# One transformer layer: token gather, attention with null keys, mixture of experts

A Trainium2 kernel in raw Bass, and a series of changes to it. Each change is traced through the code, then its result is given.

For each batch row, Pool gathers table rows into `h`, and VectorE adds a bias and normalises them. Attention then runs in a loop over pairs of heads: TensorE projects and transposes through PSUM banks, ScalarE and VectorE move the results to SBUF, and the head outputs are added back into `h`. After a third normalisation, TensorE computes gate logits in bank 2, VectorE picks two experts per token, and the experts plus a shared one accumulate into `h`, which SP stores. The engines run separate instruction streams ordered by named semaphores, many of whose thresholds grow with the batch or pair index. VectorE's `chain` semaphore orders its own dependent steps and is cleared at phase ends.

## The inputs

The reference program's inputs, by name, type and shape:

~~~text
x: int32 [2, 2048]
L0_tok_weight: float32 [256, 50257]
L0_tok_bias: float32 [256]
L0_attn_norm_g: float32 [256]
L0_attn_norm_b: float32 [256]
L0_attn_Wq: float32 [256, 1024]
L0_attn_Wkv: float32 [256, 2048]
L0_attn_q_scale: float32 [64]
L0_attn_k_scale: float32 [64]
L0_attn_null_kv: float32 [16, 4, 64]
L0_attn_Wout: float32 [1024, 256]
L0_ffn_gate_w: float32 [8, 256]
L0_ffn_lb_bias: float32 [8]
L0_ffn_w1: float32 [8, 256, 256]
L0_ffn_w2: float32 [8, 256, 256]
L0_ffn_cfc: float32 [256, 256]
L0_ffn_cproj: float32 [256, 256]
~~~

## The kernel

This version passes the check below. Parts that the changes do not touch are left out, as marked.

~~~python
import concourse.bass as bass
from concourse import mybir
from contextlib import ExitStack
def lm_tower_kernel(nc, x, table, tok_bias, norm_g, norm_b, Wq, Wkv, q_scale, k_scale, null_kv, Wout,
                    gate_w, lb_bias, w1, w2, cfc, cproj, out):
    fp32, fp16, bf16 = mybir.dt.float32, mybir.dt.float16, mybir.dt.bfloat16
    i32, u32 = mybir.dt.int32, mybir.dt.uint32
    ALU = mybir.AluOpType
    ACT = mybir.ActivationFunctionType
    AX = mybir.AxisListType
    NB, N = x.shape
    V, D = table.shape
    DH = q_scale.shape[0]
    H = Wq.shape[1] // DH
    NN = null_kv.shape[1] // 2
    E, HF = w1.shape[0], w1.shape[2]
    C = D // 128
    FC = HF // 128
    T = N // 128
    G = 4
    GW = G * 128
    NG = T // G
    NP = H // 2
    PG = T // 2
    EA = E + 1
    UNITS = sum((it // G) + 1 for it in range(T))
    BLKS = sum(1 + G * (ig + 1) for ig in range(NG))
    start = 2.0 ** -0.5
    SLOPE = [start * start ** i for i in range(H)]
    QK_SCALE = 8.0
    LN_EPS = 1e-5
    NEG = -1e30
    ROW_A, ROW_B = 64, 96
    ctx = ExitStack()
    with ctx:
        def sb(name, shape, dt=fp32):
            return ctx.enter_context(nc.sbuf_tensor(name, shape, dt))
        def sem(name):
            return ctx.enter_context(nc.semaphore(name))
# ... lines 40 to 105 left out
        ot = sb("ot", [128, 2, GW])
        lg = sb("lg", [128, T, E])
        lgb = sb("lgb", [128, T, E])
        top = sb("top", [128, T, 8])
        topi = sb("topi", [128, T, 8], u32)
        topf = sb("topf", [128, T, 8])
        oh0 = sb("oh0", [128, T, E])
        oh1 = sb("oh1", [128, T, E])
        sig = sb("sig", [128, T, E])
        wsum = sb("wsum", [128, T])
        wmoe = sb("wmoe", [128, T, EA])
        relu = halves[:, 0:N].rearrange("p (z f n) -> p z f n", z=2, f=FC)
        hid = halves[:, N:2 * N].rearrange("p (z f n) -> p z f n", z=2, f=FC)
        ps = ctx.enter_context(nc.psum_tensor("ps", [128, 8, 512], fp32))
        def bank(b):
            return ps[:, b, :]
        def bank16(b):
            return ps[:, b, :].bitcast(fp16)
        c_par = sem("c_par")
        e_par = sem("e_par")
        c_pool = sem("c_pool")
        c_act = sem("c_act")
        c_dve = sem("c_dve")
        c_pe = sem("c_pe")
        chain = sem("chain")
        chain_a = sem("chain_a")
        idx_in = sem("idx_in")
        var_ready = sem("var_ready")
        var_eps = sem("var_eps")
        rstd_ready = sem("rstd_ready")
        ssq_ready = sem("ssq_ready")
        nsq_ready = sem("nsq_ready")
        rnorm_ready = sem("rnorm_ready")
        gathered = [sem(f"gathered{i}") for i in range(NG)]
        x_ready = sem("x_ready")
        xt_ready = sem("xt_ready")
        xt_out = sem("xt_out")
        wqkv_in = sem("wqkv_in")
        wo_in = sem("wo_in")
        proj_done = sem("proj_done")
        sq_ready = sem("sq_ready")
        v_read = sem("v_read")
        qk_read = sem("qk_read")
        scaled = sem("scaled")
        hi_ready = sem("hi_ready")
        blk_ready = sem("blk_ready")
        tr_done = sem("tr_done")
        ta_done = sem("ta_done")
        tb_done = sem("tb_done")
        null_ready = sem("null_ready")
# ... lines 156 to 169 left out
        y_ready = sem("y_ready")
        yt_ready = sem("yt_ready")
        yt_out = sem("yt_out")
        gate_ready = sem("gate_ready")
        lg_ready = sem("lg_ready")
        ex_ready = sem("ex_ready")
        h1_ready = sem("h1_ready")
        relu_ready = sem("relu_ready")
        hid_ready = sem("hid_ready")
        h2_ready = sem("h2_ready")
        h2_added = sem("h2_added")
        stored = sem("stored")
        waited = sem("waited")
        NPAR = 11
        def blocks():
            for ig in range(NG):
                yield ig, None
                for jt in range(G * (ig + 1)):
                    yield ig, jt
        def first_col(ig, jt):
            return 0 if jt is None else 128 * max(jt - G * ig, 0)
        def apart(eng):
            eng.sem_inc(waited, 1)
        block = ctx.enter_context(nc.Block())
        @block.sync
        def _(sp):
            sp.dma_start(bias_bc[:, :], tok_bias.partition_broadcast(128)).then_inc(c_par, 16)
            with nc.allow_non_contiguous_dma(reason="small parameter columns"):
                sp.dma_start(g_col[:, :], norm_g.rearrange("(c p) -> p c", p=128)).then_inc(c_par, 16)
                sp.dma_start(b_col[:, :], norm_b.rearrange("(c p) -> p c", p=128)).then_inc(c_par, 16)
            for j in range(4):
                sp.dma_start(scl_bc[:, j, :], (q_scale if j < 2 else k_scale).partition_broadcast(128)).then_inc(c_par, 16)
            sp.dma_start(lb_bc[:, :], lb_bias.partition_broadcast(128)).then_inc(c_par, 16)
            sp.dma_start(gw[:, :, :], gate_w.rearrange("(c p) e -> p c e", p=128)).then_inc(c_par, 16)
            nkv = null_kv.rearrange("h (n t) d -> (h n) t d", t=2)
            sp.dma_start(null_k[:, :], nkv[:, 0, :]).then_inc(c_par, 16)
            sp.dma_start(null_v[:, :, 0:DH], null_kv.rearrange("h (n t) d -> n h t d", t=2)[:, :, 1, :]).then_inc(c_par, 16)
            wq_v = Wq.rearrange("(c p) (n m) -> p c n m", p=128, m=128)
            wkv_v = Wkv.rearrange("(c p) (z n m) -> p c z n m", p=128, m=128, z=2)
            wo_v = Wout.rearrange("(n p) d -> n p d", p=128)
            def load_experts():
                sp.dma_start(w1s[:, 0:E, :, :], w1.rearrange("e (c p) f -> p e c f", p=128)).then_inc(e_par, 16)
                sp.dma_start(w2s[:, 0:E, :, :], w2.rearrange("e (c p) d -> p e c d", p=128)).then_inc(e_par, 16)
                sp.dma_start(w1s[:, E, :, :], cfc.rearrange("(c p) f -> p c f", p=128)).then_inc(e_par, 16)
                sp.dma_start(w2s[:, E, :, :], cproj.rearrange("(c p) d -> p c d", p=128)).then_inc(e_par, 16)
            load_experts()
            with sp.Fori(0, NB) as b:
                for i in range(NG):
                    sp.wait_ge(gathered[i], b * 16 * G)
                with nc.allow_non_contiguous_dma(reason="token numbers"):
                    sp.dma_start(idx[:, :], x.rearrange("b (t p) -> b p t", p=128)[b, :, :]).then_inc(idx_in, 16)
                with sp.Fori(0, NP) as p:
                    t = b * NP + p
                    sp.wait_ge(proj_done, t * PG)
                    sp.dma_start(wqkv[:, :, 0, :], wq_v[:, :, p, :]).then_inc(wqkv_in, 16)
                    sp.dma_start(wqkv[:, :, 1, :], wkv_v[:, :, 0, p, :]).then_inc(wqkv_in, 16)
                    sp.dma_start(wqkv[:, :, 2, :], wkv_v[:, :, 1, p, :]).then_inc(wqkv_in, 16)
                    sp.wait_ge(w_ready, t * 2 * NG)
                    sp.dma_start(wo[:, :], wo_v[p, :, :]).then_inc(wo_in, 16)
                sp.wait_ge(h2_added, (b + 1) * EA * T // 2)
                sp.dma_start(out.rearrange("b (t p) d -> b p t d", p=128)[b, :, :, :], h[:, :, :]).then_inc(stored, 16)
            sp.wait_ge(stored, 16 * NB)
        @block.gpsimd
        def _(pool):
            n = [0]
            def made(ins):
                n[0] += 1
                ins.then_inc(c_pool, 1)
                pool.wait_ge(c_pool, n[0])
            def done():
                pool.wait_ge(c_pool, n[0])
            for m, v in ((ident, 0.0), (mask_a, 0.0), (mask_b, 0.0), (ones16, 1.0), (kb, 0.0), (qb, 0.0),
                         (aug, 0.0), (mx, NEG), (null_kb, 0.0), (minus_half, -0.5),
                         (eps, LN_EPS)):
                made(pool.memset(m[:], v))
            for i in range(H):
                made(pool.memset(slopes[:, i:i + 1], SLOPE[i]))
            made(pool.memset(vt[:, :, :, DH:DH + 1], 1.0))
            made(pool.memset(null_v[:, :, DH:DH + 1], 1.0))
            made(pool.memset(wmoe[:, :, E:E + 1], 1.0))
            done()
# ... lines 251 to 266 left out
            done()
            made(pool.tensor_tensor(btab[:, :, :], key_pos[:, 0:T].unsqueeze(1).to_broadcast([128, H, T]),
                                    slopes[:, :].unsqueeze(2).to_broadcast([128, H, T]), ALU.mult))
            made(pool.tensor_tensor(btab_null[:, :, :], null_pos[:, :].unsqueeze(1).to_broadcast([NN, H, NG]),
                                    slopes[0:NN, :].unsqueeze(2).to_broadcast([NN, H, NG]), ALU.mult))
            made(pool.tensor_tensor(shift0[:, :, :], group_pos[:, :].unsqueeze(1).to_broadcast([128, H, T]),
                                    slopes[:, :].unsqueeze(2).to_broadcast([128, H, T]), ALU.mult))
            made(pool.tensor_copy(ident16[:, :], ident[:, :]))
            made(pool.tensor_copy(identb[:, :], ident[:, :]))
            pool.wait_ge(c_par, 16 * NPAR)
            made(pool.tensor_scalar(scl_bc[:, 2:4, :], scl_bc[:, 2:4, :], QK_SCALE, None, ALU.mult))
            made(pool.tensor_tensor(null_sq[:, :], null_k[:, :], null_k[:, :], ALU.mult))
            done()
            POOL_CONSTS[0] = n[0]
            pool.wait_ge(c_dve, 1)
            pool.tensor_scalar(null_n[:, :], null_n[:, :], 1e-24, None, ALU.max).then_inc(c_pool, 1)
            pool.wait_ge(c_pool, n[0] + 1)
            pool.tensor_tensor(null_n[:, :], null_n[:, :], minus_half[0:H * NN, 0:1], ALU.pow).then_inc(c_pool, 1)
            def inverse_root(k):
                pool.wait_ge(var_ready, k + 1)
                pool.tensor_tensor(var[:, :], mv[:, :, 1], eps[:, :], ALU.add).then_inc(var_eps, 1)
                pool.wait_ge(var_eps, k + 1)
                pool.tensor_tensor(rstd[:, :], var[:, :], minus_half[:, :], ALU.pow).then_inc(rstd_ready, 1)
            with pool.Fori(0, NB) as b:
                pool.wait_ge(idx_in, 16 * (b + 1))
                pool.wait_ge(stored, 16 * b)
                apart(pool)
                for u in range(T):
                    pool.indirect_dma_start(h[:, u, :], None, table[:, :],
                                            bass.IndirectOffsetOnAxis(ap=idx[:, u:u + 1], axis=0),
                                            bounds_check=V - 1, oob_is_err=False).then_inc(gathered[u // G], 16)
                inverse_root(b * 3)
                inverse_root(b * 3 + 1)
                with pool.Fori(0, NP) as p:
                    t = b * NP + p
                    def inverse_norm(g):
                        pool.wait_ge(ssq_ready, t * PG + g + 1)
                        apart(pool)
                        pool.tensor_scalar(nsq[:, :], ssq[:, :], 1e-24, None, ALU.max).then_inc(nsq_ready, 1)
                        pool.wait_ge(nsq_ready, t * PG + g + 1)
                        pool.tensor_tensor(rnorm[:, :], nsq[:, :], minus_half[:, 0:8], ALU.pow).then_inc(rnorm_ready, 1)
                    for g in range(PG):
                        inverse_norm(g)
# ... lines 310 to 314 left out
                        nc.gpsimd.tensor_tensor(tqs[:, g % 2, :].rearrange("p (u n) -> p u n", u=2),
                                                tqk[:, g % 2, :].rearrange("p (u n) -> p u n", u=2),
                                                scl_bc[:, :, :].rearrange("p a d -> p (a d)").unsqueeze(1).to_broadcast([128, 2, 4 * DH]),
                                                ALU.mult).then_inc(scaled, 1)
                inverse_root(b * 3 + 2)
        @block.scalar
        def _(act):
            na = [0]
            def link(ins):
                na[0] += 1
                ins.then_inc(chain_a, 1)
                act.wait_ge(chain_a, na[0])
# ... lines 327 to 330 left out
            with act.Fori(0, NB) as b:
# ... lines 332 to 339 left out
                with act.Fori(0, NP) as p:
                    t = b * NP + p
                    def square(g):
                        act.wait_ge(proj_done, t * PG + g + 1)
                        act.wait_ge(qk_read, t * PG + (g - 1 if g >= 2 else 0))
                        nc.scalar.activation(sq[:, g % 2, :], bank((5, 0)[g % 2]), ACT.Square).then_inc(sq_ready, 1)
                        nc.scalar.activation(vt[:, 2 * g:2 * g + 2, :, 0:DH],
                                             bank((7, 1)[g % 2])[:, 0:256].rearrange("p (u a d) -> p u a d", u=2, a=2),
                                             ACT.Copy).then_inc(v_read, 1)
                    def high(g):
                        act.wait_ge(scaled, t * PG + g + 1)
                        act.wait_ge(tr_done, t * PG + (g - 1 if g >= 2 else 0))
                        for z in range(2):
                            last = nc.scalar.activation(
                                blk[:, g % 2, :, z, :, z, :],
                                tqs[:, g % 2, :].rearrange("p (u z a d) -> p u z a d", u=2, z=2, a=2)[:, :, z, :, :], ACT.Copy)
                        last.then_inc(hi_ready, 1)
                    def evac(g):
                        act.wait_ge(tr_done, t * PG + g + 1)
                        nc.scalar.activation(qk_a[:, :, :, g * 256:g * 256 + 256],
                                             bank16((6, 2)[g % 2]).rearrange("p (z a n) -> p z a n", z=2, a=2),
                                             ACT.Copy).then_inc(ta_done, 1)
                    for g in range(PG + 2):
                        if g < PG:
# ... lines 364 to 399 left out
                for u in range(T):
                    act.wait_ge(yt_ready, b * T + u + 1)
                    nc.scalar.activation(xT[:, :, u * 128:u * 128 + 128],
                                         bank(u % 2)[:, 0:C * 128].rearrange("p (c n) -> p c n", c=C), ACT.Copy).then_inc(yt_out, 1)
                act.wait_ge(lg_ready, b + 1)
                nc.scalar.activation(sig[:, :, :], lg[:, :, :], ACT.Exp, scale=-1.0).then_inc(ex_ready, 1)
                m = 0
                for e in range(EA):
# ... lines 408 to 414 left out
        def _(dve):
            nd = [0]
            def link(ins):
                nd[0] += 1
                ins.then_inc(chain, 1)
                dve.wait_ge(chain, nd[0])
            dve.wait_ge(c_pool, POOL_CONSTS[0])
            nc.vector.tensor_reduce(null_n[:, :], null_sq[:, :], AX.X, ALU.add).then_inc(c_dve, 1)
            dve.wait_ge(c_pool, POOL_CONSTS[0] + 2)
            link(nc.vector.tensor_scalar(null_k[:, :], null_k[:, :], null_n[:, 0:1], None, ALU.mult))
            link(nc.vector.tensor_tensor(null_k[:, :], null_k[:, :], scl_bc[0:H * NN, 2, :], ALU.mult))
            link(nc.vector.tensor_copy(null_blk[:, 1, :], null_k[:, :]))
            link(nc.vector.tensor_tensor(null_blk[:, 0, :], null_k[:, :], null_blk[:, 1, :], ALU.subtract))
            nc.vector.tensor_copy(topf[:, 0, :], iota8[:, :]).then_inc(c_dve, 1)
            dve.wait_ge(c_dve, 2)
            apart(dve)
            dve.sem_clear(chain)
            def step(ins):
                nd[0] += 1
                ins.then_inc(chain, 1)
                return nd[0]
            def norm_stats(k, rows):
                got = [step(nc.vector.bn_stats(stats[:, u, :], rows[:, u, :])) for u in range(T)]
                for u in range(T):
                    dve.wait_ge(chain, got[u])
                    last = nc.vector.bn_aggr(mv[:, u, :], stats[:, u, :])
                last.then_inc(var_ready, 1)
                dve.wait_ge(rstd_ready, k + 1)
            with dve.Fori(0, NB) as b:
                nd[0] = 0
                for u in range(T):
                    if u % G == 0:
                        dve.wait_ge(gathered[u // G], (b + 1) * 16 * G)
                    step(nc.vector.tensor_tensor(h[:, u, :], h[:, u, :], bias_bc[:, :], ALU.add))
                dve.wait_ge(chain, nd[0])
                norm_stats(b * 3, h)
                for u in range(T):
                    step(nc.vector.tensor_scalar(xs[:, u, :], h[:, u, :], mv[:, u, 0:1], rstd[:, u:u + 1], ALU.subtract, ALU.mult))
                dve.wait_ge(chain, nd[0])
                norm_stats(b * 3 + 1, xs)
                for u in range(T):
                    dve.wait_ge(xt_ready, b * T + (u - 1 if u >= 2 else 0))
                    nc.vector.tensor_scalar(xn[:, u % 2, :], xs[:, u, :], mv[:, u, 0:1], rstd[:, u:u + 1],
                                            ALU.subtract, ALU.mult).then_inc(x_ready, 1)
                apart(dve)
                dve.sem_clear(chain)
                with dve.Fori(0, NP) as p:
                    t = b * NP + p
                    nd[0] = 0
                    def norms(g):
                        dve.wait_ge(sq_ready, t * PG + g + 1)
                        nc.vector.tensor_reduce(ssq[:, :], sq[:, g % 2, :].rearrange("p (a d) -> p a d", d=DH),
                                                AX.X, ALU.add).then_inc(ssq_ready, 1)
                        dve.wait_ge(rnorm_ready, t * PG + g + 1)
                        dve.wait_ge(scaled, t * PG + (g - 1 if g >= 2 else 0))
                        nc.vector.tensor_tensor(tqk[:, g % 2, :].rearrange("p (a d) -> p a d", d=DH),
                                                bank((5, 0)[g % 2]).rearrange("p (a d) -> p a d", d=DH),
                                                rnorm[:, :].unsqueeze(2).to_broadcast([128, 8, DH]), ALU.mult).then_inc(qk_read, 1)
                    def low(g):
                        dve.wait_ge(hi_ready, t * PG + g + 1)
                        for z in range(2):
                            last = nc.vector.tensor_tensor(
                                blk[:, g % 2, :, z, :, 1 - z, :],
                                tqs[:, g % 2, :].rearrange("p (u z a d) -> p u z a d", u=2, z=2, a=2)[:, :, z, :, :],
                                blk[:, g % 2, :, z, :, z, :], ALU.subtract)
                        last.then_inc(blk_ready, 1)
                    def evac(g):
                        dve.wait_ge(ta_done, t * PG + g + 1)
                        src = bank16((6, 2)[g % 2]).rearrange("p (z a n) -> p z a n", z=2, a=2)
                        nc.vector.tensor_copy(qb[0:64, :, g * 256:g * 256 + 256], src[0:64, 0, :, :])
                        nc.vector.tensor_copy(kb[0:64, :, g * 256:g * 256 + 256], src[64:128, 1, :, :]).then_inc(tb_done, 1)
                    for g in range(PG + 2):
                        if g < PG:
                            norms(g)
                        if 1 <= g <= PG:
                            low(g - 1)
                        if g >= 2:
                            evac(g - 2)
                    for hd in range(2):
                        nc.vector.tensor_scalar(qb[ROW_A:ROW_A + 1, hd, :], ones16[ROW_A:ROW_A + 1, :],
                                                slopes[ROW_A:ROW_A + 1, bass.ds(2 * p + hd, 1)], None, ALU.mult).then_inc(slope_row, 1)
                    k = 0
                    for hd in range(2):
# ... lines 498 to 507 left out
                        dve.wait_ge(a_read, t * 2 * (UNITS + 1) + k)
                        link(nc.vector.tensor_reduce(rowmax[:, :], mx[:, :, :], AX.X, ALU.max))
                        nc.vector.tensor_tensor(aug[:, hd, :, 32:33].rearrange("p u n -> p (u n)"), shift0[:, 2 * p + hd, :],
                                                rowmax[:, :], ALU.subtract).then_inc(aug_ready, 1)
                        dve.wait_ge(aug_ready, 2 * t + hd + 1)
                    m = 0
                    for hd in range(2):
                        for ig in range(NG):
                            m += 1 + G * (ig + 1)
                            dve.wait_ge(pv_done, t * 2 * BLKS + m)
                            o = bank(4 + ig % 2).rearrange("p (s d) -> p s d", s=G)
                            link(nc.vector.reciprocal(rec[:, :], o[:, :, DH]))
                            nc.vector.tensor_tensor(op[:, G * ig:G * ig + G, hd, :], o[:, :, 0:DH],
                                                    rec[:, :].unsqueeze(2).to_broadcast([128, G, DH]), ALU.mult).then_inc(o_read, 1)
                            dve.wait_ge(o_read, t * 2 * NG + hd * NG + ig + 1)
                    for k in range(2 * NG):
                        dve.wait_ge(w_ready, t * 2 * NG + k + 1)
                        hh = h[:, 2 * k:2 * k + 2, :].rearrange("p u d -> p (u d)")
                        nc.vector.tensor_tensor(hh, bank(6 + k % 2), hh, ALU.add).then_inc(w_added, 1)
                    dve.wait_ge(w_added, t * 2 * NG + 2 * NG)
                    apart(dve)
                    dve.sem_clear(chain)
                nd[0] = 0
                norm_stats(b * 3 + 2, h)
                for u in range(T):
                    nc.vector.tensor_scalar(xs[:, u, :], h[:, u, :], mv[:, u, 0:1], rstd[:, u:u + 1],
                                            ALU.subtract, ALU.mult).then_inc(y_ready, 1)
                dve.wait_ge(gate_ready, b + 1)
                logit = bank(2)[:, 0:T * E].rearrange("p (u e) -> p u e", e=E)
                nc.vector.tensor_copy(lg[:, :, :], logit).then_inc(lg_ready, 1)
                dve.wait_ge(lg_ready, b + 1)
                link(nc.vector.tensor_tensor(lgb[:, :, :], lg[:, :, :], lb_bc[:, :].unsqueeze(1).to_broadcast([128, T, E]), ALU.add))
                for u in range(T):
                    link(nc.vector.max(top[:, u, :], lgb[:, u, :]))
                    link(nc.vector.max_index(topi[:, u, :], top[:, u, :], lgb[:, u, :]))
                link(nc.vector.tensor_copy(topf[:, :, :], topi[:, :, :]))
                for z, m in ((0, oh0), (1, oh1)):
                    link(nc.vector.tensor_tensor(m[:, :, :], iota8[:, :].unsqueeze(1).to_broadcast([128, T, E]),
                                                 topf[:, :, z:z + 1].to_broadcast([128, T, E]), ALU.is_equal))
                link(nc.vector.tensor_tensor(oh0[:, :, :], oh0[:, :, :], oh1[:, :, :], ALU.add))
                dve.wait_ge(ex_ready, b + 1)
                link(nc.vector.tensor_scalar(sig[:, :, :], sig[:, :, :], 1.0, None, ALU.add))
                link(nc.vector.reciprocal(sig[:, :, :], sig[:, :, :]))
                link(nc.vector.tensor_tensor(sig[:, :, :], sig[:, :, :], oh0[:, :, :], ALU.mult))
                link(nc.vector.tensor_reduce(wsum[:, :], sig[:, :, :], AX.X, ALU.add))
                link(nc.vector.tensor_scalar(wsum[:, :], wsum[:, :], 1e-6, None, ALU.add))
                link(nc.vector.reciprocal(wsum[:, :], wsum[:, :]))
                link(nc.vector.tensor_tensor(wmoe[:, :, 0:E], sig[:, :, :], wsum[:, :].unsqueeze(2).to_broadcast([128, T, E]), ALU.mult))
                def square(m):
                    dve.wait_ge(relu_ready, b * EA * NG + m + 1)
                    dve.wait_ge(h2_ready, b * EA * T // 2 + (2 * (m - 1) if m >= 2 else 0))
                    z = 2 * (m % 2)
                    nc.vector.scalar_tensor_tensor(out=hid[:, m % 2, :, :], in0=ps[:, z:z + FC, :], scalar=0.0,
                                                   in1=relu[:, m % 2, :, :], op0=ALU.max, op1=ALU.mult).then_inc(hid_ready, 1)
                def add(m):
                    e, ig = divmod(m, NG)
                    for k in range(2):
                        dve.wait_ge(h2_ready, b * EA * T // 2 + 2 * m + k + 1)
                        for s in range(2):
                            u = G * ig + 2 * k + s
                            last = nc.vector.scalar_tensor_tensor(out=h[:, u, :], in0=bank(4 + (2 * m + k) % 4)[:, s * D:s * D + D],
                                                                  scalar=wmoe[:, u, e:e + 1], in1=h[:, u, :], op0=ALU.mult, op1=ALU.add)
                        last.then_inc(h2_added, 1)
                for m in range(EA * NG + 1):
# ... lines 572 to 575 left out
                    if m >= 1:
                        add(m - 1)
                dve.wait_ge(h2_added, (b + 1) * EA * T // 2)
                apart(dve)
                dve.sem_clear(chain)
        @block.tensor
        def _(pe):
            mm = nc.tensor.matmul
            pe.wait_ge(c_pool, POOL_CONSTS[0])
            pe.wait_ge(c_dve, 2)
            nc.tensor.transpose(bank16(0)[:, 0:H * NN], null_blk[:, :, :].rearrange("p a d -> p (a d)"),
                                ident16[0:H * NN, 0:H * NN]).then_inc(c_pe, 1)
            pe.wait_ge(c_act, 2)
            with pe.Fori(0, NB) as b:
# ... lines 590 to 599 left out
                with pe.Fori(0, NP) as p:
# ... lines 601 to 616 left out
                    def turn(g):
                        pe.wait_ge(blk_ready, t * PG + g + 1)
                        pe.wait_ge(ta_done, t * PG + (g - 1 if g >= 2 else 0))
                        pe.wait_ge(tb_done, t * PG + (g - 1 if g >= 2 else 0))
                        dst = bank16((6, 2)[g % 2]).rearrange("p (z a s n) -> p z a s n", z=2, a=2, s=2)
                        for z in range(2):
                            for hd in range(2):
                                for s in range(2):
                                    last = nc.tensor.transpose(dst[:, z, hd, s, :],
                                                               blk[:, g % 2, s, z, hd, :, :].rearrange("p a d -> p (a d)"), ident16[:, :])
                        last.then_inc(tr_done, 1)
                    for g in range(PG + 1):
                        if g < PG:
                            project(g)
                        if g >= 1:
                            turn(g - 1)
                    pe.wait_ge(ta_done, (t + 1) * PG)
                    pe.wait_ge(tb_done, (t + 1) * PG)
                    pe.wait_ge(v_read, (t + 1) * PG)
# ... lines 636 to 668 left out
                    def scores(m):
# ... lines 670 to 677 left out
                        else:
# ... lines 679 to 683 left out
                            if diag:
                                last = mm(dst[:, 0:128], identb[:, :], mask_b[:, :], start=False, stop=True)
                        last.then_inc(s_ready, 1)
                    def products(m):
# ... lines 688 to 694 left out
                        for s in range(c0 // 128, G):
                            a = s * 128 - c0
                            final = jt == G * ig + s
                            if jt is None:
                                last = mm(o[:, s, 0:DH + 1], probs[0:NN, m % 4, a:a + 128], vn[:, hd, :],
                                          start=(s == 0), stop=False, skip_group_check=True)
                            else:
                                last = mm(o[:, s, 0:DH + 1], probs[:, m % 4, a:a + 128], vt[:, jt, hd, :],
                                          start=False, stop=final, skip_group_check=True)
                        last.then_inc(pv_done, 1)
                    for m in range(len(todo) + 2):
# ... lines 706 to 711 left out
                    def turn_out(ig):
                        pe.wait_ge(ot_copied, t * NG + (ig - 1 if ig >= 2 else 0))
                        for s in range(G):
                            last = nc.tensor.transpose(bank(4 + ig % 2)[:, s * 128:s * 128 + 128],
                                                       op[:, G * ig + s, :, :].rearrange("p a d -> p (a d)"), ident[:, :])
                        last.then_inc(ot_ready, 1)
                    turn_out(0)
                    for ig in range(NG):
                        if ig + 1 < NG:
                            turn_out(ig + 1)
                        pe.wait_ge(ot_copied, t * NG + ig + 1)
                        for z in range(2):
                            k = 2 * ig + z
                            pe.wait_ge(w_added, t * 2 * NG + (k - 1 if k >= 2 else 0))
                            for s in range(2):
                                last = mm(bank(6 + k % 2)[:, s * D:s * D + D], ot[:, ig % 2, (2 * z + s) * 128:(2 * z + s + 1) * 128],
                                          wo[:, :], start=True, stop=True)
                            last.then_inc(w_ready, 1)
                pe.wait_ge(w_added, (b + 1) * NP * 2 * NG)
                pe.wait_ge(e_par, 64)
                for u in range(T + 1):
                    if u < T:
                        pe.wait_ge(y_ready, b * T + u + 1)
                        pe.wait_ge(yt_out, b * T + (u - 1 if u >= 2 else 0))
                        for c in range(C):
                            last = nc.tensor.transpose(bank(u % 2)[:, c * 128:c * 128 + 128], xs[:, u, c * 128:c * 128 + 128], ident[:, :])
                        last.then_inc(yt_ready, 1)
                    if u >= 1:
                        pe.wait_ge(yt_out, b * T + u)
                        for c in range(C):
                            last = mm(bank(2)[:, (u - 1) * E:u * E], xT[:, c, (u - 1) * 128:u * 128], gw[:, c, :], start=(c == 0), stop=(c == C - 1))
                last.then_inc(gate_ready, 1)
                pe.wait_ge(lg_ready, b + 1)
                pe.wait_ge(ex_ready, b + 1)
                def first(m):
                    e, ig = divmod(m, NG)
                    pe.wait_ge(hid_ready, b * EA * NG + (m - 1 if m >= 2 else 0))
                    for f in range(FC):
                        for c in range(C):
                            last = mm(bank(2 * (m % 2) + f), w1s[:, e, c, f * 128:f * 128 + 128], xT[:, c, ig * GW:ig * GW + GW],
                                      start=(c == 0), stop=(c == C - 1))
                    last.then_inc(h1_ready, 1)
                def second(m):
                    e, ig = divmod(m, NG)
                    pe.wait_ge(hid_ready, b * EA * NG + m + 1)
                    for z in range(2):
                        k = 2 * m + z
                        pe.wait_ge(h2_added, b * EA * T // 2 + (k - 3 if k >= 4 else 0))
                        for s in range(2):
                            for f in range(FC):
                                last = mm(bank(4 + k % 4)[:, s * D:s * D + D], hid[:, m % 2, f, (2 * z + s) * 128:(2 * z + s + 1) * 128],
                                          w2s[:, e, f, :], start=(f == 0), stop=(f == FC - 1))
                        last.then_inc(h2_ready, 1)
                for m in range(EA * NG + 1):
# ... lines 766 to 770 left out
POOL_CONSTS = [0]
_NAMES = ["x", "table", "tok_bias", "norm_g", "norm_b", "Wq", "Wkv", "q_scale", "k_scale", "null_kv", "Wout",
          "gate_w", "lb_bias", "w1", "w2", "cfc", "cproj"]
def kernel(x, L0_tok_weight, L0_tok_bias, L0_attn_norm_g, L0_attn_norm_b, L0_attn_Wq, L0_attn_Wkv, L0_attn_q_scale,
           L0_attn_k_scale, L0_attn_null_kv, L0_attn_Wout, L0_ffn_gate_w, L0_ffn_lb_bias, L0_ffn_w1, L0_ffn_w2,
# ... lines 776 to 786 left out
    for name, v in zip(_NAMES, values):
        a = np.ascontiguousarray(v)
        arrays[f"in_{name}"] = a
        args.append(nc.dram_tensor(f"in_{name}", a.shape, mb.dt.from_np(a.dtype), kind="ExternalInput").ap())
    shape = (x.shape[0], x.shape[1], L0_tok_weight.shape[0])
    args.append(nc.dram_tensor("out_0", shape, mb.dt.float32, kind="ExternalOutput").ap())
# ... lines 793 to 796 left out
~~~

## The check

Each version is built for the chip and then run in the instruction-level simulator with its race detector on. The run must end, and the outputs must be finite and agree with the reference within bounds. A version can fail by a data race (a PSUM bank conflict among them), a semaphore race, a deadlock, NaN or inf, wrong values, a read of memory that it has not written, or a refusal by the build. The simulator fills memory that was never written with NaN and refuses most reads of bytes that still belong to an earlier tile.

## Change 1, to the kernel above

~~~diff
--- before.py
+++ after.py
@@ -479,7 +479,7 @@
                                 blk[:, g % 2, :, z, :, z, :], ALU.subtract)
                         last.then_inc(blk_ready, 1)
                     def evac(g):
-                        dve.wait_ge(ta_done, t * PG + g + 1)
+                        dve.wait_ge(tr_done, t * PG + g + 1)
                         src = bank16((6, 2)[g % 2]).rearrange("p (z a n) -> p z a n", z=2, a=2)
                         nc.vector.tensor_copy(qb[0:64, :, g * 256:g * 256 + 256], src[0:64, 0, :, :])
                         nc.vector.tensor_copy(kb[0:64, :, g * 256:g * 256 + 256], src[64:128, 1, :, :]).then_inc(tb_done, 1)
~~~

The VectorE `evac` now waits on `tr_done`, the transposes' semaphore, instead of on `ta_done`, which ScalarE's `evac` raises after its own copy. Two things are to be checked: whether `turn` still waits for both readers before it rewrites `bank16((6, 2)[g % 2])`, and whether VectorE's reads of that bank are kept apart from ScalarE's read of it into `qk_a`.

`turn(g)` on TensorE waits for `ta_done` and for `tb_done`, each at `t * PG + (g - 1 if g >= 2 else 0)`. ScalarE's copy raises `ta_done` once per group, and VectorE's second copy raises `tb_done` once per group. `turn(2)`, the next writer of bank 6 after `turn(0)`, needs a count of 1 from each in the first pass. Both readers of group 0 are finished by then, so the rewrite stays ordered.

For `g = 0` and `t = 0`, ScalarE's copy into `qk_a` waits for `tr_done` at 1 and reads bank 6 on partitions 0–127. VectorE's copies now wait for the same count and read partitions 0–63, then 64–127, of that bank. ScalarE's copy reports its end through `ta_done`, which VectorE's `evac` no longer awaits; `sq_ready` and `hi_ready` are raised by `square` and `high`.

One increment therefore releases both reads. The Trainium skill's page "PSUM — Partial Sum Buffer" counts a ScalarE read beside a VectorE read of one bank and quadrant as a collision, so the two race on bank 6.

Verdict: it fails with a data race.

Result: the version failed with a data race.

~~~text
PsumBankConflict: PSUM bank conflict (core 0): DVE READ(ps) and the earlier Activation READ(ps) both use PSUM bank 6, partitions 0-31, and nothing orders them: the earlier instruction is Activation instruction #66 and engine DVE is only synchronized with Activation instructions through #65. Two engines may not access one 2048-byte PSUM bank within the same 32-partition quadrant at the same time, reads included and whether or not their bytes overlap (here partitions 0-127 on Activation and 0-63 on DVE): the bank is one single-ported RAM per partition and the hardware does not arbitrate. On trn2 the NEFF runs to completion and NRT reports TRAINIUM_NC_ERROR_TYPE_PSUM_COLLISION (NRT_EXEC_COMPLETED_WITH_ERR, code 1004), a colliding read can return corrupted data and a colliding Activation or DVE write is mostly dropped; measured for every pairing of a PE write, an Activation read or write and a DVE read or write in one block, clean across quadrants and across banks. Order the two with a semaphore wait, or put them on different banks. (neuron-cc's scheduler fences such pairs, in a pass concourse does not run; Tile serializes the accesses to each PSUM bank.)
[cut]
~~~

## Change 2, to the kernel above

~~~diff
--- before.py
+++ after.py
@@ -535,8 +535,7 @@
                 dve.wait_ge(gate_ready, b + 1)
                 logit = bank(2)[:, 0:T * E].rearrange("p (u e) -> p u e", e=E)
                 nc.vector.tensor_copy(lg[:, :, :], logit).then_inc(lg_ready, 1)
-                dve.wait_ge(lg_ready, b + 1)
-                link(nc.vector.tensor_tensor(lgb[:, :, :], lg[:, :, :], lb_bc[:, :].unsqueeze(1).to_broadcast([128, T, E]), ALU.add))
+                link(nc.vector.tensor_tensor(lgb[:, :, :], logit, lb_bc[:, :].unsqueeze(1).to_broadcast([128, T, E]), ALU.add))
                 for u in range(T):
                     link(nc.vector.max(top[:, u, :], lgb[:, u, :]))
                     link(nc.vector.max_index(topi[:, u, :], top[:, u, :], lgb[:, u, :]))
~~~

The addition that fills `lgb` now reads the logits from PSUM through `logit` instead of from `lg`, and VectorE's wait on `lg_ready` before it is removed. Two things are to be checked: whether the read of `bank(2)` for `lgb` finishes before `first` writes that bank, and whether ScalarE's `ACT.Exp` still reads `lg` only after the copy into it has completed.

VectorE now reads bank 2 twice: in the `tensor_copy` into `lg`, which raises `lg_ready`, and in the `tensor_tensor` into `lgb`, which raises `chain`. In front of the expert phase TensorE has `pe.wait_ge(lg_ready, b + 1)` and `pe.wait_ge(ex_ready, b + 1)`. The first is met when the copy ends, the second when ScalarE's `ACT.Exp` ends, and neither depends on the addition queued behind the copy. `first(1)` writes `bank(2 * (m % 2) + f)`, which is bank 2 at `f = 0`. Its own wait asks `hid_ready` for `b * EA * NG + 0`, a count of 0 in the first batch. TensorE can thus write bank 2 while VectorE still reads the logits there. The Trainium skill's page "PSUM — Partial Sum Buffer" lists that pairing as a bank collision.

`ACT.Exp` stands behind `act.wait_ge(lg_ready, b + 1)`, and the copy raises `lg_ready` once per batch on completion. The removed wait was VectorE's own, so that read of `lg` stays ordered. The unordered pair is the `lgb` read and the matmul write on bank 2.

Verdict: it fails with a data race.

Result: the version failed with a data race.

~~~text
PsumBankConflict: PSUM bank conflict (core 0): PE WRITE(ps) and the earlier DVE READ(ps) both use PSUM bank 2, partitions 0-31, and nothing orders them: the earlier instruction is DVE instruction #1448 and engine PE is only synchronized with DVE instructions through #1447. Two engines may not access one 2048-byte PSUM bank within the same 32-partition quadrant at the same time, reads included and whether or not their bytes overlap (here partitions 0-127 on DVE and 0-127 on PE): the bank is one single-ported RAM per partition and the hardware does not arbitrate. On trn2 the NEFF runs to completion and NRT reports TRAINIUM_NC_ERROR_TYPE_PSUM_COLLISION (NRT_EXEC_COMPLETED_WITH_ERR, code 1004), a colliding read can return corrupted data and a colliding Activation or DVE write is mostly dropped; measured for every pairing of a PE write, an Activation read or write and a DVE read or write in one block, clean across quadrants and across banks. Order the two with a semaphore wait, or put them on different banks. (neuron-cc's scheduler fences such pairs, in a pass concourse does not run; Tile serializes the accesses to each PSUM bank.)
[cut]
~~~

## Change 3, to the kernel above

~~~diff
--- before.py
+++ after.py
@@ -728,7 +728,6 @@
                                           wo[:, :], start=True, stop=True)
                             last.then_inc(w_ready, 1)
                 pe.wait_ge(w_added, (b + 1) * NP * 2 * NG)
-                pe.wait_ge(e_par, 64)
                 for u in range(T + 1):
                     if u < T:
                         pe.wait_ge(y_ready, b * T + u + 1)
~~~

The change removes TensorE's wait for `e_par` to reach 64, which stood before the gate and expert phase of each batch. Two things are to be checked: whether the gate matmuls' operand `gw` is ordered through `c_par` and `c_pool`, and whether some remaining wait orders the four `load_experts` transfers into `w1s` and `w2s` before `first` and `second` read them.

Eleven transfers raise `c_par`: `bias_bc`, `g_col`, `b_col`, four into `scl_bc`, `lb_bc`, `gw`, `null_k` and `null_v`. Pool waits for 16 * 11 = 176 before its last two `made` calls, and `POOL_CONSTS[0]` includes those two. TensorE waits for `c_pool` at `POOL_CONSTS[0]` before its batch loop, so `gw` has landed before any gate matmul.

SP issues the four `load_experts` transfers ahead of the load into `idx`. That load has 128 as its leading dimension on both sides. By the Trainium skill's page "DMA: Bandwidth & Descriptors" it therefore runs on all 16 DMA engines, and each engine's semaphore increment lands only after every earlier write of that engine. `idx_in` at 16 thus proves that `w1s` and `w2s` are complete.

Pool waits for `idx_in` before its gathers. VectorE waits for `gathered[u // G]` at 16 * 4 = 64 in the first batch before it touches `h`, and its later writes to `xs` raise `y_ready`. TensorE waits for `y_ready` in the gate loop, ahead of `first` and `second`, so the expert weights are read after they land.

Verdict: it passes the check.

Result: the version passed the check.
